# A change to a kernel

A Trainium2 kernel in raw Bass. Each change is traced through the code before it is run; then its result is given, and at the end why.

## The inputs

From the reference program:

~~~python
kernel_name = 'mk_vit_tower_d2_tok_img1024_r4_12b890'
~~~

The reference program's inputs, by name, type and shape:

~~~text
x: float32 [64, 3, 96, 96]
L0_tok_W: float32 [256, 768]
L0_tok_b: float32 [256]
L0_tok_cls_token: float32 [1, 1, 256]
L0_tok_pos_enc: float32 [1, 37, 256]
L0_attn_Wqkv: float32 [256, 768]
L0_attn_bqkv: float32 [768]
L0_attn_Wout: float32 [256, 256]
L0_attn_bout: float32 [256]
L0_attn_rel_emb: float32 [257, 16]
L0_ffn_sg: float32 [704, 256]
L0_ffn_su: float32 [704, 256]
L0_ffn_sd: float32 [256, 704]
L0_ffn_rg: float32 [7, 704, 256]
L0_ffn_ru: float32 [7, 704, 256]
L0_ffn_rd: float32 [7, 256, 704]
L0_ffn_wr: float32 [7, 256]
L0_ffn_rb: float32 [7]
L1_attn_Wq: float32 [256, 256]
L1_attn_Wk: float32 [256, 256]
L1_attn_Wv: float32 [256, 256]
L1_attn_Wo: float32 [256, 256]
L1_attn_bo: float32 [256]
L1_ffn_w_gate: int32 [768, 256]
L1_ffn_w_up: int32 [768, 256]
L1_ffn_w_down: int32 [256, 768]
~~~

## The kernel

This version passes the check below. Parts that the changes do not touch are left out, as marked.

~~~python
from collections import namedtuple
from contextlib import ExitStack
import concourse.bass as bass
import numpy as np
from concourse import mybir
ALU = mybir.AluOpType
ACT = mybir.ActivationFunctionType
F32 = mybir.dt.float32
I32 = mybir.dt.int32
U32 = mybir.dt.uint32
F32R = mybir.dt.float32r
AX_X = mybir.AxisListType.X
P = 128
IMAGES, CHANNELS, SIDE, PATCH = 64, 3, 96, 16
T = (SIDE // PATCH) ** 2 + 1
D = 256
DK = D // P
# ... lines 18 to 20 left out
ADDED = T + 2
TOKENS = IMAGES * T
GI = 8
GROUPS = IMAGES // GI
N = GI * T
PAIRS = GI // 2
W2 = 2 * T
PITCH = 64
HEADS = 16
HD = D // HEADS
HG = 4
HP = HEADS // 2
R64 = P // 2
HW = HG * T
# ... lines 35 to 52 left out
FREE = 2
def hidden_chunks(width):
    return [min(P, width - a) for a in range(0, width, P)]
def vit_kernel(nc, xT, onehot, embW, embAdd, consts, qkv0, qkvb0, wo0, wob0, bias0, qkv1, wo1, wob1,
               gu0, dn0, ew, rT, rb, gu1, dn1, xs, ys, out):
    with ExitStack() as ctx:
        def sb(name, shape, dt=F32):
            return ctx.enter_context(nc.sbuf_tensor(name, shape, dt))
        def sem(name):
            return ctx.enter_context(nc.semaphore(name))
        ps = ctx.enter_context(nc.psum_tensor("ps", [P, 8, 512], F32))
        h = sb("h", [P, DK, TOKENS])
        cst = sb("cst", [P, CONST.width])
        ident, mean_w, ones = CONST.of(cst, "ident"), CONST.of(cst, "mean"), CONST.of(cst, "ones")
        before = CONST.of(cst, "before")[0:W2]
        headmask, prio = CONST.of(cst, "headmask"), CONST.of(cst, "prio")
        pairsum = CONST.of(cst, "pairsum")[0:W2]
        region0, token2 = CONST.of(cst, "region0"), CONST.of(cst, "token2")
        eps_t = sb("eps_t", [P, 1])
        zero_t = sb("zero_t", [P, 1])
        arena_at = -(-nc.sbuf_base // 32) * 32
        arena = sb("arena", [P, EXPERTS * EW])
        used = [0]
        def carve(name, *shape, rows=P, dt=F32):
            t = nc.alloc_sbuf_tensor_at(name, [rows, *shape], dt, offset=arena_at + 4 * used[0])
            used[0] += -(-int(np.prod(shape)) // 8) * 8
            assert used[0] <= EXPERTS * EW
            return t[:]
        def halves(name, *shape, rows=P):
            return [carve(f"{name}_{part}", *shape, rows=rows, dt=F32R) for part in ("hi", "lo")]
        KT = carve("KT", DK, N)
        Km = [carve(f"Km{b}", DK, HG, W2) for b in range(2)]
        Sb = [carve(f"Sb{b}", HEADS, T) for b in range(2)]
        PTs = [carve(f"PTs{b}", HP, W2, rows=W2) for b in range(2)]
        RTs = [carve(f"RTs{b}", DK * W2) for b in range(2)]
        OTn = [carve(f"OTn{b}", DK, N) for b in range(2)]
        OTs = halves("OTs", DK, N)
        xa = [halves("xa0", DK, N)]
        QT = carve("QT", DK, N)
        qkv_w, out_w = carve("qkv_w", DK, 3 * D), carve("out_w", DK, D)
        qkv_p, out_p = halves("qkv_p", DK, 3 * D), halves("out_p", DK, D)
        both = embedding_at = used[0]
        emb_a = carve("emb_a", D, rows=ADDED)
        one_s = carve("one_s", N, rows=ADDED)
        x_in = carve("x_in", 2, PK, N)
        emb_p, add_p = halves("emb_p", PK, D), halves("add_p", D, rows=ADDED)
        one_r = carve("one_r", N, rows=ADDED, dt=F32R)
        x_p = [halves(f"x_p{b}", PK, N) for b in range(2)]
        used[0] = both
        xa.append(halves("xa1", DK, N))
        as_int = used[0]
        gu1_i, dn1_i = carve("gu1_i", DK, 2 * I1, dt=I32), carve("dn1_i", 6, D, dt=I32)
        used[0] = as_int
        gu1_w, dn1_w = carve("gu1_w", DK, 2 * I1), carve("dn1_w", 6, D)
        gu1_hi, dn1_hi = carve("gu1_hi", DK, 2 * I1, dt=F32R), carve("dn1_hi", 6, D, dt=F32R)
        merge = used[0]
        yg = [carve(f"yg{b}", PAIRS, 2, D, rows=W2) for b in range(2)]
        used[0] = merge
        gu1_lo, dn1_lo = carve("gu1_lo", DK, 2 * I1, dt=F32R), carve("dn1_lo", 6, D, dt=F32R)
        gu1_p, dn1_p = (gu1_hi, gu1_lo), (dn1_hi, dn1_lo)
        xf1 = [xa[0]]
        used[0] = 0
        xf1.append(halves("xf1_1", DK, N))
        Hf1 = [halves(f"Hf1_{b}", N) for b in range(LAG + 1)]
        qkv_b = sb("qkv_b", [P, 3 * DK])
        out_b = [sb(f"out_b{l}", [P, DK]) for l in range(2)]
        bias = [sb(f"bias{l}", [P, HEADS, T]) for l in range(2)]
        norm_at = -(-nc.sbuf_base // 32) * 32
        cen = sb("cen", [P, DK, N])
        squ = sb("squ", [P, DK, N])
        lnv = sb("lnv", [P, N])
        rsd = sb("rsd", [P, N])
        xn = [sb(f"xn{b}", [P, DK, N]) for b in range(2)]
        vts = sb("vts", [P, PAIRS * 2 * XW])
        VT = vts[:, 0:DK * 2 * N].rearrange("p (c i a k) -> p c i a k", c=DK, i=GI, a=2)
        Vb = [sb(f"Vb{b}", [W2, 2, D]) for b in range(2)]
        tile_w = [[nc.alloc_sbuf_tensor_at(f"tile_w{half}{part}", [P, 2 * DK, IH], F32R,
                                           offset=norm_at + 4 * (2 * half + part) * 2 * DK * IH)[:]
                   for part in range(2)] for half in range(2)]
        assert nc.sbuf_base - norm_at >= 4 * 8 * DK * IH
        prs_at = -(-nc.sbuf_base // 32) * 32
        prs = sb("prs", [P, PAIRS * 2 * XW])
        qkv_w1 = nc.alloc_sbuf_tensor_at("qkv_w1", [P, DK, 3 * D], F32, offset=prs_at)[:]
        out_w1 = nc.alloc_sbuf_tensor_at("out_w1", [P, DK, D], F32, offset=prs_at + 4 * DK * 3 * D)[:]
        Pr = [prs[:, b * HEADS * T:(b + 1) * HEADS * T].rearrange("p (h k) -> p h k", k=T) for b in range(2)]
        mx = [sb(f"mx{b}", [P, HEADS]) for b in range(2)]
        shared_at = -(-nc.sbuf_base // 32) * 32
        shared = sb("shared", [P, EW])
# ... lines 141 to 149 left out
        xt = [sb(f"xt{b}", [P, XW]) for b in range(2)]
        yt = [sb(f"yt{b}", [P, D]) for b in range(2)]
        Sg = [sb(f"Sg{b}", [P, N]) for b in range(2)]
        Hd = [sb(f"Hd{b}", [P, N]) for b in range(LAG + 1)]
        r_w = sb("r_w", [P, DK, EXPERTS])
        r_b = sb("r_b", [P, PAIRS * EXPERTS])
        rt = sb("rt", [P, 11, PAIRS * EXPERTS])
        place = sb("place", [P, EXPERTS])
        rows_x = [r[0:W2].rearrange("p (a k d) -> p a k d", a=PAIRS, k=2) for r in (prs, vts)]
        slot = [sb(f"slot{b}", [W2, 2, PAIRS], U32) for b in range(2)]
        slot_f = sb("slot_f", [W2, 2, PAIRS])
        token_of = sb("token_of", [W2, PAIRS, 2])
        tile_to_f = [sb(f"tile_to_f{b}", [P, 1]) for b in range(2)]
        tile_to = [sb(f"tile_to{b}", [P, 1], U32) for b in range(2)]
        ends = sb("ends", [1, EXPERTS], I32)
        zero_x = sb("zero_x", [P, XW])
        table = sb("table", [1, 2, TILES], I32)
# ... lines 167 to 185 left out
        A = [counted("mean_mm var_mm proj_mm S_mm PT_mm V_mm O_mm out_mm "
                     "cen squ lnv rsd xn xh xl proj km sb mx sc ex PTs Vb lns RTs OTn OTh OTs res", f"a{l}_")
# ... lines 188 to 297 left out
        def _(pool):
            def km(a, g, p):
# ... lines 300 to 303 left out
                src = KT[:, :, p * W2:(p + 1) * W2].unsqueeze(2).to_broadcast([P, DK, HG, W2])
                pool.tensor_tensor(Km[p % 2], src, headmask.unsqueeze(1).unsqueeze(3).to_broadcast([P, DK, HG, W2]),
                                   ALU.mult).then_inc(a.km, 1)
            def lower_out(a, g, gb):
                pool.wait_ge(a.OTh, g + 1)
                pool.tensor_tensor(OTs[1], OTn[gb], OTs[0].bitcast(F32), ALU.subtract).then_inc(a.OTs, 1)
            def norm(s, g, b):
                pool.wait_ge(s.rsd, FREE + g + 1)
                pool.tensor_tensor(xn[b][:], cen[:], rsd[:].unsqueeze(1).to_broadcast([P, DK, N]),
                                   ALU.mult).then_inc(s.xn, 1)
            def lower_x(s, g, b, x):
                pool.wait_ge(s.xh, g + 1)
                pool.tensor_tensor(x[1], xn[b][:], x[0].bitcast(F32), ALU.subtract).then_inc(s.xl, 1)
            def attention(l):
                a = A[l]
                pool.wait_ge(s_upper, 2 * l + 2)
                pool.tensor_tensor(qkv_p[1], (qkv_w, qkv_w1)[l], qkv_p[0].bitcast(F32), ALU.subtract).then_inc(s_lower, 1)
                pool.tensor_tensor(out_p[1], (out_w, out_w1)[l], out_p[0].bitcast(F32), ALU.subtract).then_inc(s_lower, 1)
# ... lines 322 to 357 left out
                if l == 1:
                    pool.wait_ge(C.h, 2 * GROUPS)
                    for k, (w, (upper, lower)) in enumerate(((gu1_w, gu1_p), (dn1_w, dn1_p))):
                        pool.wait_ge(s_upper, 5 + k)
                        pool.tensor_tensor(lower, w, upper.bitcast(F32), ALU.subtract).then_inc(s_lower, 1)
# ... lines 363 to 407 left out
            for l in range(2):
                for q in (0, PITCH):
                    tab = bias[l][q:q + T]
                    pool.affine_select(out=tab, in_=tab, compare_op=ALU.is_ge, fill=-BIG, base=0,
                                       pattern=[[0, HEADS], [-1, T]], channel_multiplier=1).then_inc(s_tab, 1)
# ... lines 413 to 422 left out
        def _(act):
# ... lines 424 to 432 left out
            for q in (0, PITCH):
                act.dma_start(bias[0][q:q + T], bias0).then_inc(s_bias, 16)
# ... lines 435 to 453 left out
            with act.Fori(0, GROUPS // 2 - 1) as i:
                for b in range(2):
                    embedding_out(2 * i + b, b)
                    upper_patches(2 * i + b + 2, b, 16 * (i + 1) + 16 * b)
            def squares(s, g):
                act.wait_ge(s.cen, FREE + g + 1)
                act.activation(squ[:], cen[:], ACT.Square).then_inc(s.squ, 1)
            def deviation(s, g, bk):
                act.wait_ge(s.var_mm, g + 1)
                act.activation(lnv[:], ps[:, bk, 0:N], ACT.Ln, bias=eps_t[:]).then_inc(s.lnv, 1)
                act.wait_ge(s.lnv, FREE + g + 1)
                act.activation(rsd[:], lnv[:], ACT.Exp, bias=zero_t[:], scale=-0.5).then_inc(s.rsd, 1)
            def upper_x(s, g, b, x):
                act.wait_ge(s.xn, FREE + g + 1)
                act.activation(x[0], xn[b][:], ACT.Copy).then_inc(s.xh, 1)
            def attention(l):
                a = A[l]
                if l == 1:
                    act.preload_act_table_set("natural_log_exp_and_others")
                act.wait_ge(s_attw, 16 * (5, 7)[l])
                if l == 1:
                    act.wait_ge(E.y_mm, TILES)
                act.activation(qkv_p[0], (qkv_w, qkv_w1)[l], ACT.Copy).then_inc(s_upper, 1)
                act.activation(out_p[0], (out_w, out_w1)[l], ACT.Copy).then_inc(s_upper, 1)
                f = F[l]
                for buf_free in (a.squ, a.lnv, a.rsd, a.proj, a.ex, a.PTs, a.lns, a.RTs, f.squ, f.lnv, f.rsd) + \
                        ((f.rowA, f.rowB) if l == 0 else ()):
                    act.sem_inc(buf_free, FREE)
                def project(g, k, bk):
                    act.wait_ge(a.proj_mm, 6 * g + k + 1)
                    src = ps[:, bk, 0:N]
                    if k < DK:
                        act.wait_ge(a.km, FREE + 4 * g)
                    if k < 2 * DK:
                        c = DK + k if k < DK else k - DK
                        act.activation((KT, QT)[k // DK][:, k % DK], src, ACT.Identity,
                                       bias=qkv_b[:, c:c + 1] if l == 0 else zero_t[:]).then_inc(a.proj, 1)
                    else:
                        twice = src.rearrange("p (i t) -> p i t", t=T).unsqueeze(2).to_broadcast([P, GI, 2, T])
                        act.activation(VT[:, k - 2 * DK], twice, ACT.Identity,
                                       bias=qkv_b[:, k:k + 1] if l == 0 else zero_t[:]).then_inc(a.proj, 1)
                def exps(n, p):
                    act.wait_ge(a.sc, FREE + n + 1)
                    act.wait_ge(a.PT_mm, n + 1)
                    act.activation(Pr[p % 2], Sb[p % 2], ACT.Exp).then_inc(a.ex, 1)
                def probs_t(n, p):
                    act.wait_ge(a.PT_mm, FREE + n + 1)
                    act.wait_ge(a.O_mm, n + 1)
                    src = ps[0:W2, 4:6, :].rearrange("p i (h q) -> p i h q", h=HP)[:, :, :, 0:T]
                    act.activation(PTs[p % 2].rearrange("p h (i q) -> p i h q", i=2), src, ACT.Copy).then_inc(a.PTs, 1)
                def shares(n, p, bk):
                    act.wait_ge(a.O_mm, FREE + n + 1)
                    act.wait_ge(a.OTn, n + 1)
                    act.activation(RTs[p % 2], ps[:, bk, 0:DK * W2], ACT.Ln, bias=zero_t[:]).then_inc(a.lns, 1)
                    act.wait_ge(a.lns, FREE + n + 1)
                    act.activation(RTs[p % 2], RTs[p % 2], ACT.Exp, bias=zero_t[:], scale=-1.0).then_inc(a.RTs, 1)
                def upper_out(g, gb):
                    act.wait_ge(a.OTn, FREE + 4 * g + 4)
                    act.wait_ge(a.out_mm, FREE + 2 * g)
                    act.activation(OTs[0], OTn[gb], ACT.Copy).then_inc(a.OTh, 1)
                def dequantise_gate_up():
                    act.wait_ge(s_w1, 32)
                    act.activation(gu1_w, gu1_i, ACT.Copy, scale=SCALE1).then_inc(s_deq, 1)
                def upper_gate_up():
                    act.wait_ge(s_deq, 1)
                    act.activation(gu1_hi, gu1_w, ACT.Copy).then_inc(s_upper, 1)
                def dequantise_down():
                    act.activation(dn1_w, dn1_i, ACT.Copy, scale=SCALE1).then_inc(s_deq, 1)
                def upper_down():
                    act.wait_ge(s_deq, 2)
                    act.activation(dn1_hi, dn1_w, ACT.Copy).then_inc(s_upper, 1)
                first, body, near, last = ORDERS[l]
                squares(a, 0)
                if l == 0:
                    embedding_out(GROUPS - 2, 0)
                deviation(a, 0, 7)
                upper_x(a, 0, 0, xa[0])
                if l == 0:
                    embedding_out(GROUPS - 1, 1)
                squares(a, 1)
                for k in range(4):
                    project(0, k, (2, 3, 7, 6)[k])
                deviation(a, 1, 2)
                project(0, 4, 6)
                project(0, 5, 3)
                upper_x(a, 1, 1, xa[1])
                exps(0, 0)
                def step(g, b, X):
                    n = 4 * g
                    if not X.first:
                        shares(n - 1, 3, X.bank("O3"))
                    probs_t(n, 0)
                    if not X.first:
                        upper_out(g - 1, 1 - b)
                    if X.first and l == 1:
                        dequantise_gate_up()
                    exps(n + 1, 1)
                    if not X.last:
                        project(g + 1, 0, X.bank("proj0"))
                        project(g + 1, 1, X.bank("proj1"))
                    shares(n, 0, X.bank("O0"))
                    probs_t(n + 1, 1)
                    if X.first and l == 1:
                        upper_gate_up()
                    if not X.last:
                        squares(*norm_ahead(l, g, X))
                    exps(n + 2, 2)
                    if not X.last:
                        project(g + 1, 2, X.bank("proj2"))
                        project(g + 1, 3, X.bank("proj3"))
                    shares(n + 1, 1, X.bank("O1"))
                    probs_t(n + 2, 2)
                    if X.first and l == 1:
                        dequantise_down()
                    exps(n + 3, 3)
                    if not X.last:
                        deviation(*norm_ahead(l, g, X), X.bank("var"))
                        project(g + 1, 4, X.bank("proj4"))
                    shares(n + 2, 2, X.bank("O2"))
                    probs_t(n + 3, 3)
                    if X.first and l == 1:
                        upper_down()
                    if not X.last:
                        if not X.near:
                            upper_x(a, g + 2, b, xa[b])
                        elif l == 1:
                            upper_x(F[1], 0, 0, xf1[0])
                        exps(n + 4, 0)
                        project(g + 1, 5, X.bank("proj5"))
                over_body(act, l, step)
                shares(4 * GROUPS - 1, 3, last.bank("O3"))
                upper_out(GROUPS - 1, 1)
            def upper_hidden(s, n, j, r):
                act.wait_ge(s.hd, FREE + n + 1)
                act.wait_ge(s.dn_mm, n + 1)
                act.activation(Hf1[j % (LAG + 1)][0][0:r], Hd[j % (LAG + 1)][0:r], ACT.Copy).then_inc(s.hh, 1)
            def silus(s, g, rows, halved):
                for j, r in enumerate(rows):
                    act.wait_ge(s.gu_mm, len(rows) * g + j + 1)
                    act.wait_ge(s.hd, len(rows) * g + j + 1)
                    act.activation(Sg[j % 2][0:r], ps[0:r, 2 * (j % 2), 0:N], ACT.Silu).then_inc(s.sg, 1)
                    if halved:
                        upper_hidden(s, len(rows) * g + j, j, r)
                    yield j
            def ffn(l):
                s = F[l]
                def r_exp(g):
                    if l == 0:
                        act.wait_ge(s.r, RCHAIN * g + 10)
                        act.activation(rt[0:W2, 9, 0:PAIRS], rt[0:W2, 8, 0:PAIRS], ACT.Exp).then_inc(s.r_ex, 1)
                def rows(g, b, half):
                    if l == 0:
                        mm_done, done = (s.rowA_mm, s.rowB_mm)[half], (s.rowA, s.rowB)[half]
                        act.wait_ge(mm_done, g + 1)
                        src = ps[0:W2, 7, :].rearrange("p (a d) -> p a d", a=2).unsqueeze(2).to_broadcast([W2, 2, 2, D])
                        act.activation(rows_x[b][:, 2 * half:2 * half + 2, :, 0:D], src, ACT.Copy).then_inc(done, 1)
                def step(g, b, first, last):
                    for j in silus(s, g, hidden_chunks((I0, I1)[l]), l == 1):
# ... lines 612 to 659 left out
                upper_weights(0, w, 0)
                upper_weights(0, w, 1)
                upper_in(0, 0)
                w = weights_of(act, 1)
                gate(0, 0)
                upper_weights(1, w, 0)
                gate(0, 1)
                upper_in(1, 1)
                upper_weights(1, w, 1)
                over_tiles(act, step)
                hidden_t(TILES - 1)
            attention(0)
            ffn(0)
            routed()
            attention(1)
            ffn(1)
        @block.vector
        def _(dve):
            def centre(s, g, bk):
                dve.wait_ge(s.mean_mm, g + 1)
                dve.tensor_tensor(cen[:], h[:, :, group(g)], ps[:, bk, 0:N].unsqueeze(1).to_broadcast([P, DK, N]),
                                  ALU.subtract).then_inc(s.cen, 1)
            def attention(l):
                a = A[l]
                f = F[l]
                for buf_free in (f.cen, f.hd, f.hl, f.y) + ((f.lg,) if l == 0 else ()):
# ... lines 686 to 707 stand in the diff
                    by_pair = lambda t: t.rearrange("p (x d) -> p x d", d=2 * HD)
                    dve.tensor_tensor(by_pair(Vb[p % 2][:].rearrange("p i d -> p (i d)")), by_pair(ps[0:W2, bk, :]),
                                      pairsum.unsqueeze(1).to_broadcast([W2, 2 * HP, 2 * HD]), ALU.mult).then_inc(a.Vb, 1)
                def normalise(g, n, p, gb, bk):
                    dve.wait_ge(a.RTs, FREE + n + 1)
                    if p == 0:
                        dve.wait_ge(a.OTs, g + 1)
                    by_chunk = lambda t: t.rearrange("p (c q) -> p c q", c=DK)
                    dve.tensor_tensor(OTn[gb][:, :, p * W2:(p + 1) * W2], by_chunk(ps[:, bk, DK * W2:2 * DK * W2]),
                                      by_chunk(RTs[p % 2]), ALU.mult).then_inc(a.OTn, 1)
                def residual(g, m, bk):
                    dve.wait_ge(a.out_mm, FREE + 2 * g + m + 1)
                    hm = h[:, m, group(g)]
                    dve.scalar_tensor_tensor(out=hm, in0=ps[:, bk, 0:N], scalar=out_b[l][:, m:m + 1], in1=hm,
                                             op0=ALU.add, op1=ALU.add).then_inc(a.res, 1)
                def add_routed(g, c, bk):
                    dve.wait_ge((C.mm0, C.mm1)[c], FREE + g + 1)
                    hc = h[:, c, group(g)]
                    dve.tensor_tensor(hc, hc, ps[:, bk, 0:N], ALU.add).then_inc(C.h, 1)
                first, body, near, last = ORDERS[l]
                if l == 1:
                    for g in range(2):
                        for c in range(DK):
                            add_routed(g, c, 6 + c)
                centre(a, 0, 6)
# ... lines 733 to 737 left out
                def step(g, b, X):
                    n = 4 * g
                    scaled(n + 1, 1)
                    if not X.first:
                        normalise(g - 1, n - 1, 3, 1 - b, X.bank("O3"))
                    greatest(n + 1, 1)
                    values(n, 0, X.bank("V0"))
                    if X.comb:
                        add_routed(g + 2, 0, X.bank("comb0"))
                        add_routed(g + 2, 1, X.bank("comb1"))
                    centred(n + 1, 1)
                    values(n + 1, 1, X.bank("V1"))
                    scaled(n + 2, 2)
                    normalise(g, n, 0, b, X.bank("O0"))
                    greatest(n + 2, 2)
                    if not X.last:
                        centre(*norm_ahead(l, g, X), X.bank("mean"))
                    centred(n + 2, 2)
                    values(n + 2, 2, X.bank("V2"))
                    scaled(n + 3, 3)
                    normalise(g, n + 1, 1, b, X.bank("O1"))
                    greatest(n + 3, 3)
                    if not X.first:
                        residual(g - 1, 0, X.bank("out0p"))
                    centred(n + 3, 3)
                    values(n + 3, 3, X.bank("V3"))
                    if not X.last:
                        scaled(n + 4, 0)
                    normalise(g, n + 2, 2, b, X.bank("O2"))
                    if not X.last:
                        greatest(n + 4, 0)
                    if not X.first:
                        residual(g - 1, 1, X.bank("out1p"))
# ... lines 771 to 773 left out
                normalise(GROUPS - 1, 4 * GROUPS - 1, 3, 1, last.bank("O3"))
                residual(GROUPS - 1, 0, last.bank("out0"))
                residual(GROUPS - 1, 1, last.bank("out1"))
            def gates(s, g, rows, halved):
                for j, r in enumerate(rows):
# ... lines 779 to 785 left out
                    if halved:
                        dve.wait_ge(s.hh, n + 1)
                        upper, lower = [t[0:r] for t in Hf1[j % (LAG + 1)]]
                        dve.tensor_tensor(lower, Hd[j % (LAG + 1)][0:r], upper.bitcast(F32), ALU.subtract).then_inc(s.hl, 1)
                    yield j
            def ffn(l):
# ... lines 792 to 798 left out
                def wide(i):
                    return c(i).unsqueeze(2).to_broadcast([W2, PAIRS, EXPERTS])
# ... lines 801 to 807 left out
                def route(g, b):
# ... lines 809 to 813 left out
                    link(dve.tensor_reduce(c(1), t(0), AX_X, ALU.max))
                    link(dve.tensor_tensor(t(2), t(0), wide(1), ALU.is_equal))
                    link(dve.tensor_tensor(t(2), t(2), pr, ALU.mult))
                    link(dve.tensor_reduce(c(3), t(2), AX_X, ALU.max))
                    link(dve.tensor_tensor(t(4), t(2), wide(3), ALU.is_equal))
                    link(dve.scalar_tensor_tensor(out=t(5), in0=t(4), scalar=-BIG, in1=t(0), op0=ALU.mult, op1=ALU.add))
                    link(dve.tensor_reduce(c(6), t(5), AX_X, ALU.max))
                    link(dve.tensor_tensor(t(7), t(5), wide(6), ALU.is_equal))
                    link(dve.tensor_tensor(t(7), t(7), pr, ALU.mult))
                    link(dve.tensor_tensor(c(8), c(6), c(1), ALU.subtract))
                    link(dve.tensor_reduce(c(3), t(7), AX_X, ALU.max))
# ... lines 825 to 836 left out
                def slots_of(g, b):
                    link = linker(RCHAIN * g + ROUTE)
                    dve.wait_ge(s.cnt_mm, g + 1)
                    link(dve.tensor_tensor(t(7), ps[R, 6, 0:PAIRS * EXPERTS].rearrange("p (a e) -> p a e", e=EXPERTS),
                                           place[R].unsqueeze(1).to_broadcast([W2, PAIRS, EXPERTS]), ALU.add))
                    for k in range(2):
                        link(dve.tensor_tensor(t(2), t(7), t(4 + k), ALU.mult))
                        link(dve.tensor_reduce(slot_f[:, k], t(2), AX_X, ALU.add))
# ... lines 845 to 847 left out
                def table_of_tiles():
# ... lines 849 to 855 left out
                    def cut(src, at, *shape):
                        v = src[:, at:at + int(np.prod(shape))]
                        return v if len(shape) == 1 else v.rearrange("p (a b) -> p a b", b=shape[1])
                    def over(v, *shape):
                        return v.unsqueeze(1).to_broadcast([v.shape[0], *shape])
                    def under(v, *shape):
                        return v.unsqueeze(2).to_broadcast([v.shape[0], *shape])
# ... lines 863 to 868 left out
                    link(dve.tensor_tensor(count_e, place[:], region0, ALU.subtract))
                    link(dve.tensor_tensor(used, over(k128, EXPERTS, KT_MAX), under(count_e, EXPERTS, KT_MAX), ALU.is_lt))
                    link(dve.tensor_reduce(tiles_e, used, AX_X, ALU.add))
                    yield
                    link(dve.tensor_tensor(tri, tri_c, over(tiles_e, EXPERTS, EXPERTS), ALU.mult))
                    link(dve.tensor_reduce(last_e, tri, AX_X, ALU.add))
                    link(dve.tensor_tensor(past, under(tile_no, TILES, EXPERTS), over(last_e, TILES, EXPERTS), ALU.is_ge))
                    link(dve.tensor_reduce(expert_t, past, AX_X, ALU.add))
                    yield
                    link(dve.tensor_tensor(gone, past, over(tiles_e, TILES, EXPERTS), ALU.mult))
                    link(dve.tensor_reduce(first_t, gone, AX_X, ALU.add))
# ... lines 880 to 910 left out
            def routed():
# ... lines 912 to 914 left out
                def lower_weights(t, w, half):
                    dve.wait_ge(s.wh, 2 * t + half + 1)
                    dve.tensor_tensor(tile_w[half][1], gate_up_of(w, half), tile_w[half][0].bitcast(F32),
                                      ALU.subtract).then_inc(s.wl, 1)
                def tile_in(t, b):
                    dve.wait_ge(s.xh, t + 1)
                    dve.tensor_tensor(xTs[b][1], ps[:, 6, 0:D], xTs[b][0].bitcast(F32), ALU.subtract).then_inc(s.xt, 1)
# ... lines 922 to 960 left out
            def lower_patches(g, b):
                dve.wait_ge(patch_hi, g + 1)
                dve.tensor_tensor(x_p[b][1], x_in[:, b], x_p[b][0].bitcast(F32), ALU.subtract).then_inc(patch_lo, 1)
            dve.wait_ge(first_hi, 1)
            dve.tensor_tensor(add_p[1], emb_a, add_p[0].bitcast(F32), ALU.subtract).then_inc(first_lo, 1)
            for half, chunks in enumerate(PK_HALVES):
                dve.wait_ge(first_hi, 2 * half + 3)
                dve.tensor_tensor(emb_p[1][:, chunks], emb_w[:, chunks], emb_p[0][:, chunks].bitcast(F32),
                                  ALU.subtract).then_inc(first_lo, 1)
                dve.wait_ge(first_hi, 2 * half + 4)
                dve.tensor_tensor(x_p[0][1][:, chunks], x_in[:, 0, chunks], x_p[0][0][:, chunks].bitcast(F32),
                                  ALU.subtract).then_inc(first_lo, 1)
# ... lines 973 to 991 left out
        def _(pe):
# ... lines 993 to 1001 left out
            def add_rows(m, bk):
                for k in (1, 0):
                    pe.matmul(ps[:, bk, 0:N], add_p[k][:, m * P:(m + 1) * P], one_r, start=k == 1, stop=False)
# ... lines 1005 to 1028 left out
            def mean(s, g, bk):
                o = ps[:, bk, 0:N]
# ... lines 1031 to 1033 left out
            def variance(s, g, bk):
                pe.wait_ge(s.squ, FREE + g + 1)
                o = ps[:, bk, 0:N]
# ... lines 1037 to 1039 left out
            def attention(l):
                a = A[l]
                for buf_free in (a.S_mm, a.PT_mm, a.O_mm, a.out_mm):
                    pe.sem_inc(buf_free, FREE)
                def read_out(name, g, X):
                    kind, k, later = Turn.parts(name)
                    n = 4 * g + k + 4 * later
                    if kind == "V":
                        pe.wait_ge(a.Vb, FREE + n + 1)
                    elif kind == "O":
                        pe.wait_ge(a.OTn, FREE + n + 1)
                    elif kind == "comb":
                        pe.wait_ge(C.h, 2 * (g + 2) + k + 1)
                    elif kind == "mean":
                        s, of = norm_ahead(l, g, X)
                        pe.wait_ge(s.cen, FREE + of + 1)
                    elif kind == "var":
                        s, of = norm_ahead(l, g, X)
                        pe.wait_ge(s.lnv, FREE + of + 1)
                    elif kind == "proj":
                        pe.wait_ge(a.proj, FREE + 6 * (g + 1) + k + 1)
                    elif kind == "out":
                        pe.wait_ge(a.res, FREE + 2 * (g + later) + k + 1)
                def project(g, b, k, bk):
                    pe.wait_ge(a.xl, g + 1)
                    col = (DK + k if k < DK else k - DK if k < 2 * DK else k) * P
                    for c in range(DK):
                        ins = mm3(ps[:, bk, 0:N], part(qkv_p, ALL, c, slice(col, col + P)), part(xa[b], ALL, c),
                                  c == 0, c == DK - 1)
# ... lines 1069 to 1075 stand in the diff
                    for c in range(DK):
                        for r in range(2):
                            for i in range(2):
                                rows, q0 = slice(r * R64, (r + 1) * R64), (2 * p + i) * T
                                ins = mm(ps[i * PITCH:i * PITCH + T, r, c * HW:(c + 1) * HW],
                                         QT[rows, c, q0:q0 + T], Km[p % 2][rows, c, :, i * T:(i + 1) * T])
                    ins.then_inc(a.S_mm, 1)
                def values(n, g, p, bk):
                    if p == 0:
                        pe.wait_ge(a.proj, FREE + 6 * g + 6)
                    for i in range(2):
                        for c in range(DK):
                            ins = pe.transpose(ps[0:W2, bk, i * D + c * P:i * D + (c + 1) * P],
                                               VT[:, c, 2 * p + i].rearrange("p a k -> p (a k)"), ident)
                    ins.then_inc(a.V_mm, 1)
                def probs_t(n, p):
                    pe.wait_ge(a.ex, FREE + n + 1)
                    pe.wait_ge(a.PTs, FREE + n)
                    pe.sem_inc(s_scores, 1)
                    for hp in range(HP):
                        for i in range(2):
                            rows = slice(i * R64, (i + 1) * R64)
                            ins = pe.transpose(ps[0:W2, 4 + i, hp * R64:(hp + 1) * R64],
                                               Pr[p % 2][rows, 2 * hp:2 * hp + 2, :].rearrange("p a k -> p (a k)"),
                                               ident[rows, rows])
                    ins.then_inc(a.PT_mm, 1)
                def outputs(n, p, bk):
                    pe.wait_ge(a.PTs, FREE + n + 1)
                    for c in range(DK):
                        for q in range(HG):
                            mm(ps[q * 2 * HD:(q + 1) * 2 * HD, bk, c * W2:(c + 1) * W2], pairsum, PTs[p % 2][:, c * HG + q])
                    pe.wait_ge(a.Vb, FREE + n + 1)
                    for c in range(DK):
                        for i in range(2):
                            for q in range(HG):
                                at = DK * W2 + c * W2 + i * T
                                ins = mm(ps[q * 2 * HD:(q + 1) * 2 * HD, bk, at:at + T],
                                         Vb[p % 2][:, i, c * P + q * 2 * HD:c * P + (q + 1) * 2 * HD],
                                         PTs[p % 2][:, c * HG + q, i * T:(i + 1) * T])
                    ins.then_inc(a.O_mm, 1)
                def out_proj(g, m, bk):
                    pe.wait_ge(a.OTs, FREE + g + 1)
                    for c in range(DK):
                        ins = mm3(ps[:, bk, 0:N], part(out_p, ALL, c, slice(m * P, (m + 1) * P)), part(OTs, ALL, c),
                                  c == 0, c == DK - 1)
                    ins.then_inc(a.out_mm, 1)
                def routed_out(g, b, c, bk):
                    pe.wait_ge(C.sum, g + 1)
                    for p in range(PAIRS):
                        ins = pe.transpose(ps[:, bk, p * W2:(p + 1) * W2], yg[b][:, p, 0, c * P:(c + 1) * P],
# ... lines 1126 to 1129 left out
                    pe.sem_inc(C.mm1, FREE)
                    for g in range(2):
                        for c in range(DK):
                            if g == 1:
                                pe.wait_ge(C.h, c + 1)
                            routed_out(g, g, c, 6 + c)
                    pe.wait_ge(C.h, 4)
                mean(a, 0, 6)
                if l == 0:
                    embed(GROUPS - 2, 0)
                variance(a, 0, 7)
                if l == 0:
                    embed(GROUPS - 1, 1)
                pe.wait_ge(a.cen, FREE + 1)
                if l == 0:
                    pe.wait_ge(emb_cp, FREE + GROUPS)
                mean(a, 1, 6)
                pe.wait_ge(s_lower, 2 * l + 2)
                project(0, 0, 0, 2)
                project(0, 0, 1, 3)
                pe.wait_ge(a.lnv, FREE + 1)
                project(0, 0, 2, 7)
                pe.wait_ge(a.cen, FREE + 2)
                project(0, 0, 3, 6)
                pe.wait_ge(a.proj, FREE + 1)
                variance(a, 1, 2)
                pe.wait_ge(a.proj, FREE + 4)
                project(0, 0, 4, 6)
                project(0, 0, 5, 3)
                scores(0, 0, 0)
                scores(1, 0, 1)
                def step(g, b, X):
                    n = 4 * g
                    def at(name, do, *args):
                        for prev, back, of in X.before(name):
                            read_out(prev, g - back, of)
                        do(*args, X.bank(name))
                    probs_t(n, 0)
# ... lines 1168 to 1207 stand in the diff
                        at("out1", out_proj, g, 1)
                over_body(pe, l, step)
            def gate_up(s, g, j, rows, product, w, x):
                nj = len(rows)
                pe.wait_ge(s.hd, nj * g + j + 1)
                for half in range(2 if rows[j] == P else 1):
                    c0 = (2 * j + half) * P
                    for c in range(DK):
                        ins = product(ps[:, 2 * (j % 2) + half, 0:N], w(c, slice(c0, c0 + P)), x(c), c == 0, c == DK - 1)
                ins.then_inc(s.gu_mm, 1)
            def down(s, g, j, rows, product, w, hidden):
                nj, r = len(rows), rows[j]
                pe.wait_ge(s.hl if product is mm3 else s.hd, FREE + nj * g + j + 1)
                if j == 0:
                    pe.wait_ge(s.y, FREE + 2 * g)
                for m in range(DK):
                    ins = product(ps[:, 4 + m, 0:N], w(slice(0, r), j, slice(m * P, (m + 1) * P)), hidden(j % (LAG + 1), slice(0, r)),
                                  start=(j == 0), stop=(j == nj - 1))
                ins.then_inc(s.dn_mm, 1)
            def ffn(l):
                s = F[l]
                rows = hidden_chunks((I0, I1)[l])
                if l == 0:
                    product = mm
                    w_gu, w_dn = (lambda c, cols: gu0_w[:, c, cols]), (lambda r, j, cols: dn0_w[r, j, cols])
                    x_of, hidden = (lambda b, c: xn[b][:, c]), (lambda b, r: Hd[b][r])
# ... lines 1234 to 1377 left out
        self.at, self.width = {}, 0
# ... lines 1379 to 1384 left out
CONST = Packed(ident=P, mean=P, ones=P, before=W2, headmask=HG, pairsum=2 * HD, prio=PAIRS * EXPERTS, region0=EXPERTS, token2=PAIRS * 2,
               k128=KT_MAX, tri=EXPERTS * EXPERTS, tile_no=TILES, tile_row=TILES)
class Turn:
# ... lines 1388 to 1390 left out
        self.first, self.last = earlier is None, bool(tail)
# ... lines 1392 to 1398 left out
    def bank(self, name):
        return BANKS[self.order.index(name) % 4]
    def before(self, name):
        at, back, of, found = self.order.index(name), 0, self, []
        while True:
# ... lines 1404 to 1410 left out
            if prev not in of.absent:
                found.append((prev, back, of))
# ... lines 1413 to 1415 left out
TENANTS = "comb0 comb1 V0 V1 proj0 proj1 O0 mean V2 proj2 proj3 O1 out0p V3 var proj4 O2 out1p proj5 O3".split()
PROLOGUE = ("var", "proj5", "proj4", "proj2")
def orders(comb):
# ... lines 1419 to 1423 left out
    last = Turn(("comb0", "comb1", "proj0", "proj1", "mean", "proj2", "proj3", "var", "proj4", "proj5"), near,
# ... lines 1425 to 1428 left out
def kernel(**inputs):
# ... lines 1430 to 1435 left out
    def cols(b):
        return b.reshape(-1, P).T
    side = SIDE // PATCH
    px = v["x"].reshape(IMAGES, CHANNELS, side, PATCH, side, PATCH).transpose(0, 2, 4, 1, 3, 5)
    px = px.reshape(IMAGES, T - 1, PK * P)
    px = np.concatenate([np.zeros((IMAGES, 1, PK * P), px.dtype), px], axis=1)
    onehot = np.zeros((ADDED, N), np.float32)
    at = np.arange(N)
    onehot[at % T, at] = 1.0
    onehot[T, at[at % T == 0]] = 1.0
    onehot[T + 1, at[at % T != 0]] = 1.0
# ... lines 1447 to 1451 left out
    CONST.of(consts, "headmask")[np.arange(P), np.arange(P) // HD % HG] = 1.0
    CONST.of(consts, "pairsum")[0:W2] = np.kron(np.eye(2), np.ones((T, HD)))
# ... lines 1454 to 1461 left out
    def gate_up(g, u):
        parts = [w[a:a + P] for a in range(0, g.shape[0], P) for w in (g, u)]
        return rows(np.concatenate(parts, axis=0).T)
    def down(d):
        w = d.T
        pad = -w.shape[0] % P
        return rows(np.concatenate([w, np.zeros((pad, D), w.dtype)], axis=0))
    def by_half(w):
        return w.reshape(-1, 2, DK, HG * HD).transpose(0, 2, 1, 3).reshape(-1, D)
    def qkv(q, k, v_):
        return np.concatenate([by_half(q), by_half(k), v_], axis=1)
    relT = v["L0_attn_rel_emb"].T
    mid = (v["L0_attn_rel_emb"].shape[0] - 1) // 2
    def expert(g, u, d):
        gu = rows(np.concatenate([g.T, u.T], axis=1)).reshape(P, -1)
        return np.concatenate([gu, down(d).reshape(P, -1)], axis=1)
    arrays = {
        "xT": px.reshape(GROUPS, N, PK, P).transpose(0, 3, 2, 1),
        "onehot": onehot,
        "embW": rows(v["L0_tok_W"].T),
# ... lines 1482 to 1487 left out
        "bias0": np.stack([relT[:, mid - q:mid - q + T] for q in range(T)]),
        "qkv1": rows(qkv(v["L1_attn_Wq"].T, v["L1_attn_Wk"].T, v["L1_attn_Wv"].T)),
        "wo1": rows(v["L1_attn_Wo"].T),
# ... lines 1491 to 1494 left out
        "rT": rows(v["L0_ffn_wr"].T),
# ... lines 1496 to 1508 left out
    return got.transpose(2, 1, 0).reshape(IMAGES, T, D)
~~~

## The check

Each version is built for the chip and then run in the instruction-level simulator with its race detector on. The run must end, and the outputs must be finite and agree with the reference within bounds. A version can fail by a data race, a semaphore race, a deadlock, NaN or inf, wrong values, a read of memory that it has not written, or a refusal by the build. The simulator fills memory that was never written with NaN and refuses most reads of bytes that still belong to an earlier tile.

## Change 1, to the kernel above

~~~diff
--- before.py
+++ after.py
@@ -686,22 +686,23 @@
                     dve.sem_inc(buf_free, FREE)
                 for buf_free in (a.cen, a.sb, a.mx, a.sc, a.Vb, a.OTn, a.res):
                     dve.sem_inc(buf_free, FREE)
+                in_bank = ps[:, 0:2, 0:DK * HW].rearrange("p r (h k) -> p r h k", k=T)
                 def scaled(n, p):
                     b = p % 2
                     dve.wait_ge(a.S_mm, FREE + n + 1)
-                    dve.wait_ge(a.ex, n + 1)
                     halves_of = lambda t: t.rearrange("p (r h) k -> p r (h k)", r=2)
-                    dve.scalar_tensor_tensor(out=halves_of(Sb[b]), in0=ps[:, 0:2, 0:DK * HW], scalar=HD ** -0.5,
+                    dve.scalar_tensor_tensor(out=ps[:, 0:2, 0:DK * HW], in0=ps[:, 0:2, 0:DK * HW], scalar=HD ** -0.5,
                                              in1=halves_of(bias[l][:]), op0=ALU.mult, op1=ALU.add).then_inc(a.sb, 1)
                 def greatest(n, p):
                     b = p % 2
                     dve.wait_ge(a.sb, FREE + n + 1)
-                    dve.tensor_reduce(mx[b][:], Sb[b], AX_X, ALU.max).then_inc(a.mx, 1)
+                    dve.tensor_reduce(mx[b][:].rearrange("p (r h) -> p r h", r=2), in_bank, AX_X, ALU.max).then_inc(a.mx, 1)
                 def centred(n, p):
                     b = p % 2
                     dve.wait_ge(a.mx, FREE + n + 1)
-                    dve.tensor_tensor(Sb[b], Sb[b], mx[b][:].unsqueeze(2).to_broadcast([P, HEADS, T]),
-                                      ALU.subtract).then_inc(a.sc, 1)
+                    dve.wait_ge(a.ex, n + 1)
+                    most = mx[b][:].rearrange("p (r h) -> p r h", r=2).unsqueeze(3).to_broadcast([P, 2, HP, T])
+                    dve.tensor_tensor(Sb[b].rearrange("p (r h) k -> p r h k", r=2), in_bank, most, ALU.subtract).then_inc(a.sc, 1)
                 def values(n, p, bk):
                     dve.wait_ge(a.V_mm, n + 1)
                     dve.wait_ge(a.O_mm, n + 1)
@@ -1069,7 +1070,7 @@
                     ins.then_inc(a.proj_mm, 1)
                 def scores(n, g, p):
                     pe.wait_ge(a.km, FREE + n + 1)
-                    pe.wait_ge(a.sb, FREE + n)
+                    pe.wait_ge(a.sc, FREE + n)
                     if p == 0:
                         pe.wait_ge(a.proj, FREE + 6 * g + 4)
                     pe.sem_inc(s_scores, 1)
@@ -1168,40 +1169,41 @@
                     if X.comb:
                         at("comb0", lambda bk: routed_out(g + 2, b, 0, bk))
                         at("comb1", lambda bk: routed_out(g + 2, b, 1, bk))
-                    scores(n + 2, g, 2)
                     at("V0", values, n, g, 0)
                     at("V1", values, n + 1, g, 1)
                     if not X.last:
                         at("proj0", project, g + 1, 1 - b, 0)
                         at("proj1", project, g + 1, 1 - b, 1)
+                    scores(n + 2, g, 2)
                     at("O0", outputs, n, 0)
                     probs_t(n + 1, 1)
                     if not X.last:
                         if X.comb:
                             pe.wait_ge(C.h, 2 * g + 6)
                         at("mean", mean, *norm_ahead(l, g, X))
-                    scores(n + 3, g, 3)
                     at("V2", values, n + 2, g, 2)
                     if not X.last:
                         at("proj2", project, g + 1, 1 - b, 2)
                         at("proj3", project, g + 1, 1 - b, 3)
+                    scores(n + 3, g, 3)
                     at("O1", outputs, n + 1, 1)
                     probs_t(n + 2, 2)
                     if not X.first:
                         at("out0p", out_proj, g - 1, 0)
-                    if not X.last:
-                        scores(n + 4, g + 1, 0)
                     at("V3", values, n + 3, g, 3)
                     if not X.last:
                         at("var", variance, *norm_ahead(l, g, X))
                         at("proj4", project, g + 1, 1 - b, 4)
+                    if not X.last:
+                        scores(n + 4, g + 1, 0)
                     at("O2", outputs, n + 2, 2)
                     probs_t(n + 3, 3)
                     if not X.first:
                         at("out1p", out_proj, g - 1, 1)
                     if not X.last:
+                        at("proj5", project, g + 1, 1 - b, 5)
+                    if not X.last:
                         scores(n + 5, g + 1, 1)
-                        at("proj5", project, g + 1, 1 - b, 5)
                     at("O3", outputs, n + 3, 3)
                     if X.last:
                         at("out0", out_proj, g, 0)
~~~

### Trace

1. Hunks in order.
- DVE `scaled`: output moves from `Sb[b]` to PSUM banks 0-1 in place; `wait_ge(a.ex, n + 1)` leaves.
- DVE `greatest`: reads `in_bank` (PSUM) and writes `mx[b]`.
- DVE `centred`: gains the `a.ex` wait, reads `in_bank`, writes `Sb[b]`.
- PE `scores`: waits on `a.sc` instead of `a.sb`.
- PE `step`: `scores(n+2)` moves behind V0, V1, proj0, proj1; `scores(n+3)` behind V2, proj2, proj3; `scores(n+4)` behind V3, var, proj4; `scores(n+5)` behind proj5.

2. Shapes. T = 37, HG = 4, so HW = 148 and DK*HW = 296 = 8*37. `in_bank` is [P,2,8,37], `most` is [P,2,8,37] and `mx` viewed (r h) is [P,2,8]. 296 fp32 fit a 512-column bank. The head order r*8+h matches `halves_of`.

3. Is each operand legal? `scaled` has one PSUM tensor input, and its bias is in SBUF. `centred` has one PSUM input, and `mx` is in SBUF. The in-place write is fp32. The Trainium skill's page "PSUM — Partial Sum Buffer" allows VectorE at most one PSUM tensor input and 4-byte writes, so these close. Rows 37..63, which the M=37 matmuls do not write, now iterate x*0.25+bias. That is a contraction and stays bounded if the start is finite; what initialises those rows is left out.

4. Does PE collide with DVE on banks 0-1? `centred(m)` waits `a.mx`, `greatest(m)` waits `a.sb`, and `scores(n)` waits `a.sc >= FREE + n`, meaning `centred(0..n-1)` finished. For n=2 the value is 4, so `centred(1)` is done. The banks are exclusive in turn; closed by `pe.wait_ge(a.sc, FREE + n)`.

5. Is `Sb[b]` overwritten under `exps`? `centred(m)` waits `a.ex >= m+1`. With FREE = 2 that is m-1 exps, so `exps(m-2)`, the last reader of the same buffer, is done. For m=3 the value is 4, so exps 0 and 1 are finished. Closed.

6. Do the new positions deadlock? At g=0 (n=0), `scores(2)` needs `centred(1)`. DVE reaches it after `values(0)` and any `add_routed`, whose PE work (V0, comb) now precedes `scores(2)`. `scores(3)` needs `centred(2)`, which is behind `normalise(0)` (O0, earlier) and `centre` (mean, earlier). `scores(4)` needs `centred(3)`, which is behind `normalise(1)` (O1) and `residual` (out0p), both earlier. proj4 may need O1's readout, and DVE gives that after `scaled(3)`, whose scores precede O1. For `scores(5)`, `centred(4)` lies in left-out lines. No cycle is visible.

7. What shares storage with the moved scores? `scores` reads `QT[rows, c, q0:q0 + T]` and `Km[p % 2]`. Km for n+2 and n+3 is filled by Pool; its wait lines are left out. KT is protected on ACT by `act.wait_ge(a.km, FREE + 4 * g)`: `project(1,0)` waits for four km operations, and km is what reads KT.

8. Is QT protected likewise? QT is one buffer, `QT = carve("QT", DK, N)`. ACT writes it in `project(g+1, 2)` and `project(g+1, 3)`, since `(KT, QT)[k // DK]` with k=2,3 selects QT. Its only wait there is `act.wait_ge(a.proj_mm, 6 * g + k + 1)`; the km wait is under `k < DK`.
Before the change PE issued `scores(n+3, g, 3)` ahead of proj2. The TensorE page of the Trainium skill has MATMULs completing in program order, so `proj_mm` from proj2 implied that the last QT read of group g was done.
Now PE issues V2, proj2, proj3, then `scores(n+3, g, 3)`. At g=0, proj2 raises `a.proj_mm` to 9, ACT's `project(1, 2)` waits for 6+2+1 = 9, and ACT then overwrites all of `QT[:,0]`. `scores(3,0,3)` still has to read columns 6T..8T of that chunk. proj3 with value 10 does the same to `QT[:,1]`.

9. Could another chain order that write after the read? ACT's preceding operations are `exps(2)`, needing `sc` of 2 and `PT_mm` of 0, `squares`, needing `cen`, and `probs_t(1)`, needing `PT_mm` of 1 and earlier `O_mm`. None implies `S_mm` of 3. In the reverse direction `scores(3)` waits km(3), `a.sc` for centred(2), and `a.proj` only if p == 0; here p is 3. Neither side orders the other. proj3's readout of its bank concerns an earlier tenant, not ACT's new QT write.

10. Middle and last trips. At g=3, n=12, `scores(15,3,3)` reads QT while `project(4,2)` may write it at `proj_mm` 27. In the last turn there is no proj2, so it is clean. `scores(n+2)` stays ahead of proj2, while `scores(n+4)` and `scores(n+5)` read the new group's QT, first covered by `a.proj >= FREE + 6(g+1) + 4`. Only `scores(n+3)` is exposed.

11. Weighing. The PSUM rework itself is ordered. The QT write by ACT against the QT read by PE is unordered in every non-last turn, starting at g=0 in layer 0. Depending on timing, values could also be wrong, but the missing order exists on every schedule and should be reported by the race detector first. Forecast: an SBUF data race on QT.

Verdict before the run: it fails with a data race (chance of passing: 4 in 100).

### Result

The version failed with a data race.

~~~text
RaceCondition: Single-core race (core 0)
WRITE(QT_64) without proper synchronization with prior op READ(QT_64) which is PE instruction #483, but this WRITE is only synchronized with PE instructions through #476.
Prior Instruction I-5261 :  PE Matmult out=[dt.float32@ps_set:[[4096, 37], [1, 148]]] in=[dt.float32@Km1_51_set:[[592, 64], [74, 4], [1, 37]], dt.float32@QT_64_set+222:[[592, 64], [1, 37]]] start_tensor_calc=True stop_tensor_calc=True tile_size=(64, 64) tile_position=(0, 0) 
Current Instruction I-1160 : ACT Activation wait:S[a0_proj_mm]>=9 out=[dt.float32@QT_64_set:[[592, 128], [1, 296]]] in=[dt.float32@ps_set+1536:[[4096, 128], [1, 296]], dt.float32@qkv_b_set:[[6, 128], [1, 1]], 1, 0] func=ActivationFunctionType.Identity  update:S[a0_proj]++1
~~~

## Trying a fix

Step 8 found it: `project(1, 2)`, ACT's I-1160, waits only for `a0_proj_mm` >= 9, which covers PE through #476; the QT read at column 222 (6T) in `scores(3, 0, 3)` is #483. The repair gives both QT writes a wait on `a.S_mm`, keeping PE's new order.

~~~diff
--- before.py
+++ after.py
@@ -485,4 +485,6 @@
                     if k < DK:
                         act.wait_ge(a.km, FREE + 4 * g)
+                    elif k < 2 * DK:
+                        act.wait_ge(a.S_mm, FREE + 4 * g)
                     if k < 2 * DK:
                         c = DK + k if k < DK else k - DK
~~~

For group g+1 the wait is FREE + 4g + 4, which includes `scores(n + 3)`, QT's last reader; group 0 needs only FREE. ACT has passed `exps(n + 2, 2)`, so `centred(n + 2)` is done, and PE needs no result of proj2 or proj3 before those scores. Pool's left-out order likely gives km(n+3) in time. Left-out uses of `s_scores` and starting values of the idle PSUM rows remain small risks. Chance of passing: 85 in 100.

The patched version passed the check.

The run confirms that ACT's new wait on `a.S_mm` orders both QT writes after group g's scores, and that the left-out Pool order, which the forecast guessed at, allows it; the patched version was not run on a chip. The patch cures the fault and keeps every move. It gives up ACT's freedom to write QT before `scores(n + 3, g, 3)` ends. Putting that call back ahead of proj2 would also mend it.

## Why change 1 failed

A semaphore orders a write after another engine's read only if the counted increment comes after that read. In the kernel before the change, `scores(n + 3, g, 3)` stood before proj2. By the Trainium skill's TensorE page MATMULs complete in program order, so proj2's increment covered the read.

A chip can be harmed too: ACT and PE are independent, so query columns of group 1 can enter group 0's scores (not run).

The trace in hindsight. The forecast was right, by the real cause. Step 8 decided it. Step 9 is false in one item: for `probs_t(1)` it says "needing `PT_mm` of 1 and earlier `O_mm`". That wait is `O_mm` >= 2, which FREE alone meets, so no output is implied. Its list also omits `shares(0)`, which needs `O_mm` >= 3. That output is issued before proj2, so the finding stands. The values 10 and 27 recount correctly. Step 3 (rows 37..63), step 6 (centred(4)) and step 7 (Pool's km waits) leaned on left-out lines. The patched version keeps the PSUM rework and the new order, so the simulator accepts them.

To carry over. When matmuls move past another producer on PE, look for a consumer whose wait on that producer also protected a buffer the moved matmuls read, here single-buffered QT behind `proj_mm`.
